# A change to a kernel

A Trainium2 kernel in raw Bass. Each change is traced through the code before it is run; then its result is given, and at the end why.

## The inputs

From the reference program:

~~~python
kernel_name = 'mk_vit_tower_d1_tok_img1024_r4_1ed54f'
~~~

The reference program's inputs, by name, type and shape:

~~~text
x: float32 [64, 3, 224, 224]
L0_tok_W: float32 [768, 256]
L0_attn_in_w: float32 [256, 256]
L0_attn_in_b: float32 [256]
L0_attn_mod_w1: float32 [256, 1024]
L0_attn_mod_b1: float32 [1024]
L0_attn_mod_w2: float32 [1024, 256]
L0_attn_mod_b2: float32 [256]
L0_attn_kernel: float32 [256, 64]
L0_attn_out_w: float32 [256, 256]
L0_attn_out_b: float32 [256]
L0_ffn_base_W: float32 [256, 256]
L0_ffn_base_b: float32 [256]
L0_ffn_shared_A: float32 [16, 256]
L0_ffn_shared_B: float32 [256, 16]
L0_ffn_routed_A: float32 [6, 16, 256]
L0_ffn_routed_B: float32 [6, 256, 16]
L0_ffn_router_W: float32 [6, 256]
L0_ffn_router_b: float32 [6]
~~~

## The kernel

This version passes the check below. Parts that the changes do not touch are left out, as marked.

~~~python
from contextlib import ExitStack
import numpy as np
import concourse.bass as bass
from concourse import mybir
F32 = mybir.dt.float32
F32R = mybir.dt.float32r
I32 = mybir.dt.int32
ACT = mybir.ActivationFunctionType
ALU = mybir.AluOpType
AX_X = mybir.AxisListType.X
P = 128
IMAGES, CHANNELS, SIDE, PATCH = 64, 3, 224, 16
GRID = SIDE // PATCH
N_TOK = GRID * GRID
FLAT = CHANNELS * PATCH * PATCH
DIM = 256
HID = 1024
# ... lines 18 to 25 left out
GROUPS = IMAGES // PAIR
GT = PAIR * N_TOK
KT = FLAT // P
DH = DIM // P
HC = HID // P
# ... lines 31 to 33 left out
BANK = 512
TILE = 128
TILES = 3
N_TILES = IMAGES * N_TOK // TILE
ROUNDS = GROUPS + 1
H_SLOTS = 12
# ... lines 40 to 46 stand in the diff
EXP2_POLY = (0.0001546734499, 0.001340038947, 0.009618036033,
             0.05550327361, 0.2402265108, 0.6931472066)
LN_STEPS = 16
GATE_STEPS = 25
EXP_STEPS = 14
# ... lines 52 to 58 stand in the diff
    done = 0
    while done < n:
# ... lines 61 to 66 left out
def tower_program(nc: bass.Bass, x_first, x_second, x_rest, tok_w, in_w, w1, w2, taps_t, out_w, base_wt,
# ... lines 68 to 70 left out
    with ctx:
        def sb(name, shape, dt=F32):
            return ctx.enter_context(nc.sbuf_tensor(name, shape, dt))
        def sem(name):
            return ctx.enter_context(nc.semaphore(name))
        def pair(name, shape):
            return sb(name + "_h", shape, F32R), sb(name + "_l", shape, F32R)
        tokw_h, tokw_l = pair("tokw", [P, KT, DIM])
        inw_h, inw_l = pair("inw", [P, DH, DIM])
        w1_h, w1_l = pair("w1", [P, DH, HID])
        w2_h, w2_l = pair("w2", [P, HC, DIM])
# ... lines 82 to 90 left out
        out_bias = sb("out_bias", [P, DIM])
# ... lines 92 to 95 left out
        patches = sb("patches", [P, KT, TILES * TILE])
        patches_h, patches_l = pair("patches", [P, KT, TILES * TILE])
        h_sb = sb("h_sb", [P, H_SLOTS, DIM])
        norm1 = sb("norm1", [P, TILES, DIM])
        norm2 = sb("norm2", [P, TILES, DIM])
# ... lines 101 to 104 left out
        gelu_h, gelu_l = pair("gelu", [P, HC, GT])
# ... lines 106 to 111 left out
        gated_h, gated_l = pair("gated", [ROUTED + 1, TILES * TILE])
        bn = sb("bn", [P, 2, TILES, 6])
        mean_var = sb("mean_var", [P, 2, TILES, 2])
        ln_tmp = sb("ln_tmp", [P, 15, 2, TILES])
        gate_small = sb("gate_small", [P, 8, TILES])
        gate_wide = sb("gate_wide", [P, 12, TILES, EXPERTS])
        y = modulated
        gated = norm1[:, :, 0:ROUTED]
        gate_cmp = norm2[:, :, :].rearrange("p t d -> p (t d)")[:, 0:2 * TILES * EXPERTS * EXPERTS]\
            .rearrange("p (c t e f) -> p c t e f", c=2, t=TILES, e=EXPERTS)
        y_sin = prod[:, :, :].rearrange("p a n -> p (a n)")[:, 0:DH * PAIR * NF]\
            .rearrange("p (m i t) -> p m i t", m=DH, i=PAIR)
        rotating = ctx.enter_context(nc.psum_tensor("rotating", [P, 3, BANK], F32))
        turn = ctx.enter_context(nc.psum_tensor("turn", [P, 2, BANK], F32))
        rows_ps = ctx.enter_context(nc.psum_tensor("rows_ps", [P, 3, BANK], F32))
        rows_flat = rows_ps[:, :, :].rearrange("p b n -> p (b n)")
# ... lines 128 to 136 stand in the diff
        out_bias_in = sem("out_bias_in")
        const_in = sem("const_in")
        patches_in = sem("patches_in")
# ... lines 140 to 142 left out
        tok_w_hi = sem("tok_w_hi")
        weight_hi = sem("weight_hi")
# ... lines 145 to 152 stand in the diff
        pe_embed = sem("pe_embed")
        pe_turn_x1 = sem("pe_turn_x1")
# ... lines 155 to 160 left out
        pe_out = sem("pe_out")
        pe_turn_x2 = sem("pe_turn_x2")
# ... lines 163 to 169 stand in the diff
        act_gelu = sem("act_gelu")
        act_gelu_hi = sem("act_gelu_hi")
# ... lines 172 to 177 left out
        dve_ln = sem("dve_ln")
        dve_norm2 = sem("dve_norm2")
        dve_x1_lo = sem("dve_x1_lo")
# ... lines 181 to 195 left out
        out_v = out.rearrange("(n p) d -> p n d", p=TILE)
        blocks = lambda w: w.rearrange("(k p) n -> p k n", p=P)
        flat_prod = prod[:, :, :].rearrange("p a n -> p (a n)")
        flat_spec = spec_y[:, :, :].rearrange("p a n -> p (a n)")
        flat_mod = modulated[:, :, :, :].rearrange("p m a t -> p (m a t)")
# ... lines 201 to 213 stand in the diff
        shared_bt_sb = flat_proj[0:RANK, 2 * DIM:3 * DIM]
        dft_wait = flat_mod[0:NF, 2 * DIM:2 * DIM + 2 * NF].rearrange("p (c f) -> p c f", c=2)
        base_wait = place(flat_prod, 0, DH, DIM)
        w1_v, w2_v = blocks(w1), blocks(w2)
        half = HID // 2
        splits = {
            "in_w": [(blocks(in_w), place(flat_proj, 0, DH, DIM), inw_h[:, :, :], inw_l[:, :, :])],
# ... lines 221 to 227 stand in the diff
            "route": [(blocks(route_w), place(flat_prod, 3 * DIM, DH, ROUTE_COLS), wide_h[:, :, DIM:WIDE],
                       wide_l[:, :, DIM:WIDE])],
            "out_w": [(blocks(out_w), place(flat_spec, 0, DH, DIM), outw_h[:, :, :], outw_l[:, :, :])],
            "routedb": [(routed_bt, flat_prod[0:ROUTED + 1, 2 * DIM:3 * DIM], routedb_h[:, :], routedb_l[:, :])],
            "base": [(blocks(base_wt), base_wait, wide_h[:, :, 0:DIM], wide_l[:, :, 0:DIM])],
# ... lines 233 to 237 left out
        def _(sp):
            def weight(n):
                for src, waiting, hi, lo in splits[n]:
# ... lines 241 to 248 stand in the diff
            def store(d):
                tiles = output_tiles(d)
                sp.wait_ge(dve_result, d + 1)
# ... lines 252 to 261 stand in the diff
            sp.dma_start(taps, taps_t).then_inc(setup_in, 16)
            sp.dma_start(tap_mats[:, 0, :], cos_tap_d).then_inc(setup_in, 16)
            sp.dma_start(tap_mats[:, 1, :], sin_tap_d).then_inc(setup_in, 16)
# ... lines 265 to 271 stand in the diff
            sp.dma_start(inverse[:, 1, :], sin_inv_d).then_inc(const_in, 16)
            sp.dma_start(rank_thr[:, :], rank_thr_d).then_inc(const_in, 16)
# ... lines 274 to 280 stand in the diff
                if i + 2 < ROUNDS:
                    load_patches(i + 2)
                if in_range(i - 3):
                    store(i - 3)
            for d in range(GROUPS - 2, ROUNDS):
                store(d)
            sp.wait_ge(result_out, 16 * ROUNDS)
        @block.gpsimd
        def _(pool):
            def split_lo(n):
                pool.wait_ge(weight_hi, ORDER.index(n) + 1)
                for src, waiting, hi, lo in splits[n]:
                    ins = pool.tensor_tensor(lo, waiting, hi.bitcast(F32), ALU.subtract)
# ... lines 294 to 311 stand in the diff
                                   gelu_h[:, 2 * j:2 * j + 2, :].bitcast(F32), ALU.subtract)\
                    .then_inc(gelu_lo_early, 1)
            def fold(g, m):
# ... lines 315 to 322 left out
                pool.tensor_tensor(folded[:, m, 0, :, 1:NF], fwd, back, ALU.add)
                pool.tensor_copy(folded[:, m, 0, :, 0:1], modulated[:, m, :, 0:1])
                pool.tensor_tensor(folded[:, m, 1, :, 1:NF], fwd, back, ALU.subtract).then_inc(pool_fold, 1)
# ... lines 326 to 334 stand in the diff
            pool.wait_ge(weight_lo, 2)
            pool.memset(folded[:, :, :, :, :], 0.0).then_inc(pad_zero, 1)
            for i in range(1, GROUPS + 1):
# ... lines 338 to 347 left out
                if i + 2 < ROUNDS:
                    patches_lo(i + 2, (0, 1))
                fold(mid, 1)
                if i + 2 < ROUNDS:
                    patches_lo(i + 2, range(2, KT))
        @block.scalar
        def _(act):
            def split_hi(n):
# ... lines 356 to 358 left out
                for src, waiting, hi, lo in splits[n]:
                    ins = act.activation(hi, waiting, ACT.Copy)
                ins.then_inc(weight_hi, 1)
            def patches_hi(r):
# ... lines 363 to 380 stand in the diff
                tiles = intake_tiles(r)
                act.wait_ge(pe_turn_x1, r + 1)
                for off, at, n in ring_spans(tiles[0] * TILE, len(tiles) * TILE, X1_RING):
                    ins = act.activation(x1_h[:, :, at:at + n], turn[:, :, off:off + n], ACT.Copy)
                ins.then_inc(act_x1_hi, 1)
            def project(g):
                for m in range(DH):
# ... lines 388 to 392 left out
                            act.wait_ge(const_in, 16 * CONST_LOADS)
                    act.activation(x_proj[:, m, :], bank(g + 1, IN[m])[:, 0:GT], ACT.Identity,
# ... lines 395 to 401 stand in the diff
                elif g > 0 and k in (4, 6):
                    act.wait_ge(gelu_lo_late, 2 * (g - 1) + k // 2 - 1)
                act.activation(gelu[:, k, :], bank(g + 1, UP[k])[:, 0:GT], ACT.Gelu,
                               bias=b1_bias[:, k:k + 1]).then_inc(act_gelu, 1)
            def gelu_hi(g, j):
                act.wait_ge(act_gelu, HC * g + 2 * j + 2)
                act.activation(gelu_h[:, 2 * j:2 * j + 2, :], gelu[:, 2 * j:2 * j + 2, :], ACT.Copy)\
                    .then_inc(act_gelu_hi, 1)
            def fold_hi(g):
                act.wait_ge(pe_turn_fold, g + 1)
                act.activation(fold_h[:, :, :], turn[0:NF, :, :], ACT.Copy).then_inc(act_fold_hi, 1)
            def y_sine(g):
                for m in range(DH):
                    act.wait_ge(pe_idft, DH * g + m + 1)
                    act.activation(y_sin[:, m], inverted[:, m, :, 1, 0:NF], ACT.Copy).then_inc(act_y_sin, 1)
            def y_hi(g):
                for m in range(DH):
                    act.wait_ge(dve_y, DH * g + m + 1)
                    for off, at, n in ring_spans(g * GT, GT, Y_RING):
                        ins = act.activation(y_h[:, m, at:at + n],
                                             y[:, m].rearrange("p i t -> p (i t)")[:, off:off + n], ACT.Copy)
                    ins.then_inc(act_y_hi, 1)
            def x2_hi(d, ps, hi):
                n = len(output_tiles(d)) * TILE
                for m in range(DH):
                    act.wait_ge(pe_turn_x2, DH * d + m + 1)
                    act.activation(hi[:, m, 0:n], ps[:, m, 0:n], ACT.Copy).then_inc(act_x2_hi, 1)
            def gated_hi(d, ps):
# ... lines 430 to 450 stand in the diff
                ins = act.activation(spec_k[:, :, img * DIM:(img + 1) * DIM],
# ... lines 452 to 461 stand in the diff
                if in_range(back):
                    fold_hi(back)
                gelu_tile(mid, 0)
                gelu_tile(mid, 1)
                gelu_hi(mid, 0)
# ... lines 467 to 472 stand in the diff
                gelu_tile(mid, 5)
                gelu_hi(mid, 2)
# ... lines 475 to 483 left out
                if i + 2 < ROUNDS:
                    patches_hi(i + 2)
                if i < GROUPS:
                    normalise(i + 1, i + 1)
                    x1_hi(i + 1)
                if in_range(back):
                    x2_hi(back, rows_ps, x2_h)
# ... lines 491 to 494 left out
            gated_hi(last - 1, turn[:, 0])
            x2_hi(last, turn, x2_h)
            x2_hi(last + 1, rotating, x1_h)
            gated_hi(last, rotating[:, 2])
# ... lines 499 to 518 stand in the diff
                for k in range(DH):
                    dve.tensor_tensor(base_wait[:, k, :], rows_ps[:, 0, k * DIM:(k + 1) * DIM], base_wait[:, k, :],
                                      ALU.add).then_inc(base_sum, 1)
            def split_w2():
                dve.wait_ge(weight_hi, ORDER.index("w2") + 1)
                for src, waiting, hi, lo in splits["w2"]:
                    ins = dve.tensor_tensor(lo, waiting, hi.bitcast(F32), ALU.subtract)
                ins.then_inc(w2_lo, 1)
            def bias_rows(n):
                return out_bias[:, :].rearrange("p (t d) -> p t d", t=1).broadcast_to([P, n, DIM])
            def keep_h(r):
                tiles = intake_tiles(r)
                if r >= 4:
# ... lines 532 to 542 stand in the diff
                    slot = tiles[1] % H_SLOTS
                    dve.tensor_tensor(h_sb[:, slot:slot + 2, :],
                                      rows_flat[:, DIM:3 * DIM].rearrange("p (t d) -> p t d", t=2),
                                      bias_rows(2), ALU.add).then_inc(dve_h, 1)
            def stats1(r):
# ... lines 548 to 562 stand in the diff
                    ins = dve.bn_stats(bn[:, which, t, :], h_sb[:, j % H_SLOTS, :])
                return ins
            def layer_norm_scales(e, stats, norms, n):
                done = [0]
                tmp = lambda c: ln_tmp[:, c, norms, 0:n]
                def link(ins, wait=True):
                    done[0] += 1
                    ins.then_inc(dve_ln, 1)
                    if wait:
                        dve.wait_ge(dve_ln, LN_STEPS * e + done[0])
                link(stats)
                mean_m2 = mean_var[:, norms, 0:n]
                link(dve.tensor_reduce(mean_m2, bn[:, norms, 0:n].rearrange("p w t (x f) -> p w t f x", x=2)
                                       [:, :, :, 1:3, :], AX_X, ALU.add), wait=False)
                diff, within, between = tmp(12), tmp(13), tmp(14)
                link(dve.tensor_tensor(diff, bn[:, norms, 0:n, 1], bn[:, norms, 0:n, 4], ALU.subtract))
                link(dve.tensor_scalar(within, mean_m2[:, :, :, 1], 1.0 / DIM, LN_EPS, ALU.mult, ALU.add),
                     wait=False)
                link(dve.scalar_tensor_tensor(out=between, in0=diff, scalar=0.25, in1=diff, op0=ALU.mult,
                                              op1=ALU.mult))
                v = tmp(2)
                link(dve.tensor_tensor(v, within, between, ALU.add))
                guess, r1, r = tmp(3), tmp(6), tmp(0)
                link(dve.tensor_scalar(guess.bitcast(I32), v.bitcast(I32), -0.5, RSQRT_MAGIC, ALU.mult, ALU.add))
                link(dve.tensor_tensor(tmp(4), guess, guess, ALU.mult))
                link(dve.scalar_tensor_tensor(out=tmp(5), in0=tmp(4), scalar=-RSQRT_K1, in1=v, op0=ALU.mult,
                                              op1=ALU.mult))
                link(dve.scalar_tensor_tensor(out=r1, in0=tmp(5), scalar=RSQRT_K1 * RSQRT_K2, in1=guess,
                                              op0=ALU.add, op1=ALU.mult))
                link(dve.tensor_scalar(tmp(7), r1, 0.375, None, ALU.mult), wait=False)
                link(dve.tensor_tensor(tmp(8), r1, r1, ALU.mult))
                link(dve.tensor_tensor(tmp(9), tmp(8), v, ALU.mult))
                link(dve.scalar_tensor_tensor(out=tmp(10), in0=tmp(9), scalar=-10.0 / 3.0, in1=tmp(9),
                                              op0=ALU.add, op1=ALU.mult))
                link(dve.scalar_tensor_tensor(out=r, in0=tmp(10), scalar=5.0, in1=tmp(7), op0=ALU.add,
                                              op1=ALU.mult))
                link(dve.scalar_tensor_tensor(out=tmp(1), in0=mean_m2[:, :, :, 0], scalar=-0.5, in1=r,
                                              op0=ALU.mult, op1=ALU.mult))
                assert done[0] == LN_STEPS
            def normalise(d, norm, which):
                for t, j in enumerate(output_tiles(d)):
                    ins = dve.tensor_scalar(norm[:, t, :], h_sb[:, j % H_SLOTS, :], ln_tmp[:, 0, which, t:t + 1],
                                            ln_tmp[:, 1, which, t:t + 1], ALU.mult, ALU.add)
                ins.then_inc(dve_norm2, 1)
            def x1_lo(r):
                tiles = intake_tiles(r)
                dve.wait_ge(act_x1_hi, r + 1)
                for off, at, n in ring_spans(tiles[0] * TILE, len(tiles) * TILE, X1_RING):
                    ins = dve.tensor_tensor(x1_l[:, :, at:at + n], turn[:, :, off:off + n],
                                            x1_h[:, :, at:at + n].bitcast(F32), ALU.subtract)
                ins.then_inc(dve_x1_lo, 1)
            def over_experts(a, n):
                return a.rearrange("p (t a) -> p t a", a=1).broadcast_to([P, n, EXPERTS])
            def gate_exp(d, rows):
# ... lines 617 to 634 left out
                link(dve.tensor_tensor(part, scaled, whole, ALU.subtract), wait=False)
# ... lines 636 to 640 left out
                link(dve.scalar_tensor_tensor(out=wide(1), in0=poly, scalar=1.0, in1=power, op0=ALU.add,
                                              op1=ALU.mult), wait=False)
                assert done[0] == EXP_STEPS
            def gate(d, rows):
# ... lines 645 to 675 left out
                dve.tensor_tensor(gated[:, 0:n, :].rearrange("p t (e r) -> p t e r", r=RANK), hidden, weight,
                                  ALU.mult).then_inc(gate_done, 1)
# ... lines 678 to 682 left out
            def modulate(g, m):
# ... lines 684 to 687 left out
                elif m == 0:
                    dve.wait_ge(const_in, 16 * CONST_LOADS)
                    dve.wait_ge(weight_lo, len(ORDER) - 1)
                dve.scalar_tensor_tensor(out=modulated[:, m, :, :].rearrange("p a t -> p (a t)"),
                                         in0=bank(g + 1, DOWN[m])[:, 0:GT], scalar=b2_bias[:, m:m + 1],
                                         in1=x_proj[:, m, :], op0=ALU.add, op1=ALU.mult).then_inc(dve_mod, 1)
            def fold_lo(g):
                dve.wait_ge(act_fold_hi, g + 1)
                dve.tensor_tensor(fold_l[:, :, :], turn[0:NF, :, :], fold_h[:, :, :].bitcast(F32),
                                  ALU.subtract).then_inc(dve_fold_lo, 1)
# ... lines 698 to 703 left out
            def imaginary_products(g):
                dve.tensor_tensor(spec_y[0:NF, 1, :], turn[0:NF, 1, :], spec_k[:, 0, :], ALU.mult)
                dve.tensor_tensor(prod[0:NF, 1, :], turn[0:NF, 0, :], spec_k[:, 1, :], ALU.mult).then_inc(dve_spec, 1)
# ... lines 707 to 712 left out
            def whole_y(g):
                for m in range(DH):
                    dve.wait_ge(act_y_sin, DH * g + m + 1)
                    dve.tensor_tensor(y[:, m, :, 0:NF], inverted[:, m, :, 0, 0:NF], y_sin[:, m], ALU.add)
                    dve.tensor_tensor(y[:, m, :, NF:N_TOK], inverted[:, m, :, 0, HALF - 1:0:-1],
                                      y_sin[:, m, :, HALF - 1:0:-1], ALU.subtract).then_inc(dve_y, 1)
# ... lines 719 to 726 left out
            def add_mixer(d, two, one):
                tiles = output_tiles(d)
# ... lines 729 to 731 left out
                dve.tensor_tensor(hs, two.rearrange("p (t d) -> p t d", t=2), hs, ALU.add).then_inc(dve_h2, 1)
                dve.wait_ge(pe_out, 2 * d + 2)
                hs = h_sb[:, slot + 2, :]
                dve.tensor_tensor(hs, one, hs, ALU.add).then_inc(dve_h2, 1)
            def x2_lo(d, ps, hi, lo):
                n = len(output_tiles(d)) * TILE
                for m in range(DH):
                    dve.wait_ge(act_x2_hi, DH * d + m + 1)
                    dve.tensor_tensor(lo[:, m, 0:n], ps[:, m, 0:n], hi[:, m, 0:n].bitcast(F32), ALU.subtract)\
                        .then_inc(dve_x2_lo, 1)
            def gated_lo(d, ps):
                n = len(output_tiles(d)) * TILE
                dve.wait_ge(act_gated_hi, d + 1)
                dve.tensor_tensor(gated_l[0:ROUTED, 0:n], ps[0:ROUTED, 0:n], gated_h[0:ROUTED, 0:n].bitcast(F32),
                                  ALU.subtract).then_inc(dve_gated_lo, 1)
            def finish(d, rows):
                tiles = output_tiles(d)
                slot, n = tiles[0] % H_SLOTS, len(tiles)
# ... lines 750 to 764 stand in the diff
                mid, back, tail = i - 1, i - 2, i - 3
                if in_range(back):
                    fold_lo(back)
                if in_range(tail):
                    gate_exp(tail, rows_ps)
                    gate(tail, rows_ps)
# ... lines 771 to 776 left out
                if in_range(tail):
                    finish(tail, rows_ps)
                if in_range(back):
# ... lines 780 to 785 stand in the diff
                if i < GROUPS:
                    stats = stats1(i + 1)
                    keep_h(i + 1)
                if in_range(back):
                    add_mixer(back, rows_ps[:, 2], bank(i, OUT)[:, 0:DIM])
                    stats = stats2(back, 1)
                layer_norm_scales(i + 1, stats, slice(0 if i < GROUPS else 1, 2 if in_range(back) else 1), 3)
                if in_range(back):
                    normalise(back, norm2, 1)
                modulate(mid, 0)
                if i < GROUPS:
                    x1_lo(i + 1)
                modulate(mid, 1)
                if in_range(back):
                    x2_lo(back, rows_ps, x2_h, x2_l)
# ... lines 801 to 813 left out
            dve.tensor_tensor(hs, rotating[:, 0].rearrange("p (t d) -> p t d", t=2), hs, ALU.add).then_inc(dve_h2, 2)
            stats2(last, 1)
            stats = stats2(last + 1, 0)
# ... lines 817 to 824 left out
            gate_exp(last, rows_ps)
            gate(last, rows_ps)
            gated_lo(last, rotating[:, 2])
            gate_exp(last + 1, turn)
            finish(last, rows_ps)
            gate(last + 1, turn)
            gated_lo(last + 1, rotating[:, 2])
            finish(last + 1, turn)
        @block.tensor
        def _(pe):
            def mm3(ps, w_h, w_l, x_h, x_l, first, last, onto_read=False):
                pe.matmul(ps, w_h, x_h, start=first, stop=False, skip_group_check=onto_read)
                pe.matmul(ps, w_h, x_l, start=False, stop=False, skip_group_check=onto_read)
                return pe.matmul(ps, w_l, x_h, start=False, stop=last, skip_group_check=onto_read)
            def embed_block(ps, high, low, t, k):
# ... lines 840 to 862 stand in the diff
                for k in range(KT):
                    ins = embed_block(rows_flat[:, t * DIM:(t + 1) * DIM], patches_h, patches_l, t, k)
                if t > 0:
# ... lines 866 to 874 stand in the diff
                pe.wait_ge(dve_norm2, d + 1)
                for m in range(DH):
                    for t in range(len(output_tiles(d))):
                        ins = pe.transpose(ps[:, m, t * TILE:(t + 1) * TILE], norm[:, t, m * P:(m + 1) * P],
                                           ident[:, :])
                    ins.then_inc(pe_turn_x2, 1)
            def spectrum_products():
                pe.wait_ge(setup_in, 16 * SETUP_LOADS)
                for c in range(2):
# ... lines 884 to 895 stand in the diff
                    for c in range(DH):
# ... lines 897 to 900 left out
            def mlp_up(g, k):
                x1 = slice((g % 2) * GT, (g % 2) * GT + GT)
# ... lines 903 to 964 left out
            def mixer_out(tile, ps):
                toks = slice((tile % Y_TILES) * TILE, (tile % Y_TILES) * TILE + TILE)
                for c in range(DH):
                    ins = mm3(ps, y_h[:, c, toks], y_l[:, c, toks], outw_h[:, c, :], outw_l[:, c, :],
                              c == 0, c == DH - 1)
                return ins
            def mixer_tiles(d, two, one):
                tiles = output_tiles(d)
                mixer_out(tiles[0], two[:, 0:DIM])
                mixer_out(tiles[1], two[:, DIM:2 * DIM]).then_inc(pe_out, 1)
                if len(tiles) == 3:
                    mixer_out(tiles[2], one).then_inc(pe_out, 1)
            first_rounds()
            pe.wait_ge(ident_in, 16)
# ... lines 979 to 990 stand in the diff
                    if back == 0:
                        pe.wait_ge(weight_lo, len(ORDER) - 1)
                    turn_fold(back)
                if in_range(tail):
# ... lines 995 to 1000 stand in the diff
                pe.wait_ge(act_in, DH * mid + 1)
# ... lines 1002 to 1004 left out
                pe.wait_ge(act_gelu, HC * mid + 1)
# ... lines 1006 to 1011 stand in the diff
                pe.wait_ge(act_gelu, HC * mid + 4)
# ... lines 1013 to 1015 left out
                if in_range(tail):
                    routed(tail, rows_ps)
                mlp_up(mid, 7)
                if in_range(tail):
# ... lines 1020 to 1025 stand in the diff
                    inverse_dft(back)
                if i < GROUPS:
# ... lines 1028 to 1033 left out
                if in_range(back):
                    pe.wait_ge(dve_y_lo, DH * back + DH)
                    mixer_tiles(back, rows_ps[:, 2], bank(i, OUT)[:, 0:DIM])
# ... lines 1037 to 1069 left out
def shape_constants():
# ... lines 1071 to 1078 left out
    earlier = np.tril(np.ones((EXPERTS, EXPERTS)), -1) * -TINY
    c32 = lambda a: np.ascontiguousarray(a, dtype=np.float32)
    return {
        "ident": c32(np.eye(P)),
        "cos_fwd": c32(fwd),
        "sin_fwd": c32(-sin[:, :NF]),
        "cos_inv": c32(np.pad(cos[:, :NF], ((0, 0), (0, 1)))),
        "sin_inv": c32(np.pad(-sin[:, :NF], ((0, 0), (0, 1)))),
        "cos_tap": c32((weight[:, None] * cos[:, :TAPS]).T),
        "sin_tap": c32((weight[:, None] * -sin[:, :TAPS]).T),
        "rank_thr": c32(np.broadcast_to(earlier, (P, TILES, EXPERTS, EXPERTS)).reshape(P, -1)),
    }
def kernel(**inputs):
    import concourse.bacc as bacc
    from concourse.bass_utils import run_bass_kernel_spmd
# ... lines 1094 to 1109 stand in the diff
        "w2": a[pre + "attn_mod_w2"],
        "taps_t": a[pre + "attn_kernel"].T,
# ... lines 1112 to 1115 left out
        "route_w": np.concatenate([a[pre + "ffn_routed_A"].reshape(ROUTED, DIM), a[pre + "ffn_router_W"]]).T,
        "routed_bt": np.concatenate([a[pre + "ffn_routed_B"].transpose(0, 2, 1).reshape(ROUTED, DIM),
                                     a[pre + "ffn_base_b"][None]]),
        "biases": np.concatenate(columns).T,
        "out_bias": np.broadcast_to(a[pre + "attn_out_b"], (P, DIM)),
        "router_bias": np.broadcast_to(a[pre + "ffn_router_b"], (P, TILES, EXPERTS)).reshape(P, -1),
        **consts,
    }
    arrays = {k: np.ascontiguousarray(v) for k, v in arrays.items()}
# ... lines 1125 to 1131 left out
~~~

## The check

Each version is built for the chip and then run in the instruction-level simulator with its race detector on. The run must end, and the outputs must be finite and agree with the reference within bounds. A version can fail by a data race, a semaphore race, a deadlock, NaN or inf, wrong values, a read of memory that it has not written, or a refusal by the build. The simulator fills memory that was never written with NaN and refuses most reads of bytes that still belong to an earlier tile.

## Change 1, to the kernel above

~~~diff
--- before.py
+++ after.py
@@ -40,7 +40,7 @@
 X1_RING = 2 * GT
 Y_TILES = 5
 Y_RING = Y_TILES * TILE
-CHUNK = 2
+CHUNKS = ((0, 1), (1, 2), (2, 4), (4, 6))
 RSQRT_MAGIC, RSQRT_K1, RSQRT_K2 = 1595932665.0, 0.703952253, 2.38924456
 TINY = 1.1754944e-38
 LOG2_E, ROUND, LEAST_EXP, EXP_BIAS, EXP_UNIT = 1.4426950408889634, 1.5 * 2.0 ** 23, -87.0, 127.0, 2.0 ** 23
@@ -52,7 +52,7 @@
 IN, UP, TURN_GATED, OUT, DOWN = (0, 1), (2, 3, 4, 5, 6, 8, 9, 10), 7, 11, (12, 13)
 USES = 14
 def intake_tiles(r):
-    return ((0, 1, 2), (3, 4))[r] if r < 2 else (3 * r - 1, 3 * r, 3 * r + 1)
+    return ((0, 1, 2, 3), (4,))[r] if r < 2 else (3 * r - 1, 3 * r, 3 * r + 1)
 def output_tiles(d):
     return tuple(range(3 * d, min(3 * d + 3, N_TILES)))
 def ring_spans(start, n, ring):
@@ -128,9 +128,9 @@
         inverted = turn[:, :, :].rearrange("p m (i x t) -> p m i x t", i=PAIR, x=2)
         def bank(i, use):
             return rotating[:, (USES * i + use) % 3]
-        tok_w_in = [sem(f"tok_w_in{n}") for n in range(KT // CHUNK)]
-        first_in = [sem(f"first_in{n}") for n in range(KT // CHUNK)]
-        second_in = sem("second_in")
+        tok_w_in = [sem(f"tok_w_in{n}") for n in range(len(CHUNKS))]
+        first_in = [sem(f"first_in{n}") for n in range(len(CHUNKS))]
+        second_in = [sem(f"second_in{n}") for n in range(len(CHUNKS))]
         weight_in = {n: sem(n + "_in") for n in ("in_w", "w1", "w2", "dft", "route", "out_w", "routedb", "base")}
         ident_in = sem("ident_in")
         setup_in = sem("setup_in")
@@ -145,8 +145,9 @@
         tok_w_lo = sem("tok_w_lo")
         weight_lo = sem("weight_lo")
         w2_lo = sem("w2_lo")
-        dve_first_lo = sem("dve_first_lo")
-        pool_first_lo = sem("pool_first_lo")
+        fifth_kept = sem("fifth_kept")
+        dve_first_norm = sem("dve_first_norm")
+        first_h = sem("first_h")
         setup_mm = sem("setup_mm")
         spectrum_ready = sem("spectrum_ready")
         base_sum = sem("base_sum")
@@ -163,7 +164,7 @@
         pe_route = sem("pe_route")
         pe_turn_gated = sem("pe_turn_gated")
         pe_ffn = sem("pe_ffn")
-        act_patches_hi = sem("act_patches_hi")
+        patches_hi_done = sem("patches_hi_done")
         act_norm1 = sem("act_norm1")
         act_x1_hi = sem("act_x1_hi")
         act_in = sem("act_in")
@@ -201,13 +202,11 @@
         flat_fold = folded[:, :, :, :, :].rearrange("p m x a t -> p (m x a t)")
         flat_proj = x_proj[:, :, :].rearrange("p m t -> p (m t)")
         flat_gelu = gelu[:, :, :].rearrange("p k t -> p (k t)")
-        flat_norm2 = norm2[:, :, :].rearrange("p t d -> p (t d)")
         place = lambda a, start, k, n: a[:, start:start + k * n].rearrange("p (k n) -> p k n", k=k)
-        tokw_wait = [place(flat_prod, 0, CHUNK, DIM), place(flat_prod, CHUNK * DIM, CHUNK, DIM),
-                     place(flat_spec, 0, CHUNK, DIM)]
+        tokw_raw = [flat_prod[:, k * DIM:(k + 1) * DIM] if k < 4 else flat_spec[:, (k - 4) * DIM:(k - 3) * DIM]
+                    for k in range(KT)]
         second_wait = h_sb[:, H_SLOTS - KT:H_SLOTS, :]
-        second_h = gelu_h[:, :, :].rearrange("p k t -> p (k t)")[:, 0:KT * DIM].rearrange("p (k t) -> p k t", k=KT)
-        second_l = gelu_l[:, :, :].rearrange("p k t -> p (k t)")[:, 0:KT * DIM].rearrange("p (k t) -> p k t", k=KT)
+        fourth_norm, fifth = norm2[:, 0, :], norm2[:, 1, :]
         taps = flat_gelu[0:TAPS, HID:HID + DIM]
         tap_mats = flat_gelu[0:TAPS, HID + DIM:HID + DIM + 2 * NF].rearrange("p (c f) -> p c f", c=2)
         shared_a_sb = flat_fold[0:RANK, 2 * DIM:3 * DIM]
@@ -221,7 +220,7 @@
             "w1": [(w1_v[:, 0, :], flat_gelu[:, 0:HID], w1_h[:, 0, :], w1_l[:, 0, :]),
                    (w1_v[:, 1, 0:half], flat_mod[:, 0:half], w1_h[:, 1, 0:half], w1_l[:, 1, 0:half]),
                    (w1_v[:, 1, half:HID], flat_fold[:, 0:half], w1_h[:, 1, half:HID], w1_l[:, 1, half:HID])],
-            "w2": [(w2_v[:, 0:3, :], place(flat_norm2, 0, 3, DIM), w2_h[:, 0:3, :], w2_l[:, 0:3, :]),
+            "w2": [(w2_v[:, 0:3, :], place(flat_gelu, HID + DIM + DIM + 3 * DIM, 3, DIM), w2_h[:, 0:3, :], w2_l[:, 0:3, :]),
                    (w2_v[:, 3:5, :], place(flat_spec, 2 * DIM, 2, DIM), w2_h[:, 3:5, :], w2_l[:, 3:5, :]),
                    (w2_v[:, 5:8, :], place(flat_gelu, HID + DIM + DIM, 3, DIM), w2_h[:, 5:8, :], w2_l[:, 5:8, :])],
             "dft": [(None, dft_wait, dft_h[:, :, 0:NF], dft_l[:, :, 0:NF])],
@@ -241,8 +240,7 @@
                     sp.dma_start(waiting, src).then_inc(weight_in[n], 16)
             def load_patches(r):
                 if r == 2:
-                    sp.wait_ge(pool_first_lo, KT // 2)
-                    sp.wait_ge(dve_first_lo, KT // 2)
+                    sp.wait_ge(pe_embed, 2)
                 else:
                     sp.wait_ge(pool_patches_lo, KT * (r - 2))
                 sp.dma_start(patches[:, :, :], x_rest[r - 2]).then_inc(patches_in, 16)
@@ -252,10 +250,9 @@
                 slot = tiles[0] % H_SLOTS
                 sp.dma_start(out_v[:, tiles[0]:tiles[-1] + 1, :], h_sb[:, slot:slot + len(tiles), :])\
                     .then_inc(result_out, 16)
-            for n in range(KT // CHUNK):
-                ks = slice(n * CHUNK, (n + 1) * CHUNK)
-                sp.dma_start(patches[:, ks, :], x_first[:, ks, :]).then_inc(first_in[n], 16)
-            sp.dma_start(second_wait, x_second).then_inc(second_in, 16)
+            for n, (k0, k1) in enumerate(CHUNKS):
+                sp.dma_start(patches[:, k0:k1, :], x_first[:, k0:k1, :]).then_inc(first_in[n], 16)
+                sp.dma_start(second_wait[:, k0:k1, :], x_second[:, k0:k1, :]).then_inc(second_in[n], 16)
             sp.dma_start(ident[:, :], ident_d).then_inc(ident_in, 16)
             sp.dma_start(out_bias[:, :], out_bias_d).then_inc(out_bias_in, 16)
             weight("in_w")
@@ -265,7 +262,6 @@
             sp.dma_start(shared_a_sb, shared_a).then_inc(setup_in, 16)
             sp.dma_start(shared_bt_sb, shared_bt).then_inc(setup_in, 16)
             weight("w1")
-            load_patches(2)
             weight("w2")
             sp.dma_start(biases[:, :], biases_d).then_inc(const_in, 16)
             sp.dma_start(inverse[:, 0, :], cos_inv_d).then_inc(const_in, 16)
@@ -274,7 +270,9 @@
             sp.dma_start(router_bias[:, :], router_bias_d).then_inc(const_in, 16)
             sp.dma_start(dft_wait[:, 0, :], cos_fwd_d).then_inc(weight_in["dft"], 16)
             sp.dma_start(dft_wait[:, 1, :], sin_fwd_d).then_inc(weight_in["dft"], 16)
-            sp.wait_ge(tok_w_lo, KT // CHUNK)
+            load_patches(2)
+            sp.wait_ge(tok_w_lo, KT)
+            sp.wait_ge(pe_embed, 4)
             for n in ("route", "out_w", "routedb", "base"):
                 weight(n)
             for i in range(1, GROUPS + 1):
@@ -294,18 +292,14 @@
                 ins.then_inc(weight_lo, 1)
             def patches_lo(r, ks):
                 for k in ks:
-                    pool.wait_ge(act_patches_hi, KT * r + k + 1)
+                    pool.wait_ge(patches_hi_done, KT * (r - 2) + k + 1)
                     pool.tensor_tensor(patches_l[:, k, :], patches[:, k, :], patches_h[:, k, :].bitcast(F32),
                                        ALU.subtract).then_inc(pool_patches_lo, 1)
-            def first_rounds_lo():
-                for k in range(0, KT, 2):
-                    pool.wait_ge(act_patches_hi, k + 1)
-                    pool.tensor_tensor(patches_l[:, k, :], patches[:, k, :], patches_h[:, k, :].bitcast(F32),
-                                       ALU.subtract).then_inc(pool_first_lo, 1)
-                for k in range(0, KT, 2):
-                    pool.wait_ge(act_patches_hi, KT + k + 1)
-                    pool.tensor_tensor(second_l[:, k, :], second_wait[:, k, :], second_h[:, k, :].bitcast(F32),
-                                       ALU.subtract).then_inc(pool_first_lo, 1)
+            def tokw_lo():
+                for k in range(KT):
+                    pool.wait_ge(tok_w_hi, k + 1)
+                    pool.tensor_tensor(tokw_l[:, k, :], tokw_raw[k], tokw_h[:, k, :].bitcast(F32), ALU.subtract)\
+                        .then_inc(tok_w_lo, 1)
             def gelu_lo(g, j):
                 pool.wait_ge(act_gelu_hi, 4 * g + j + 1)
                 pool.tensor_tensor(gelu_l[:, 2 * j:2 * j + 2, :], gelu[:, 2 * j:2 * j + 2, :],
@@ -326,9 +320,9 @@
             pool.memset(gated_h[ROUTED:ROUTED + 1, :].bitcast(F32), 1.0).then_inc(ones_row, 1)
             pool.memset(gated_l[ROUTED:ROUTED + 1, :].bitcast(F32), 0.0).then_inc(ones_row, 1)
             pool.wait_ge(ones_row, 2)
-            first_rounds_lo()
+            tokw_lo()
             split_lo("in_w")
-            pool.wait_ge(dve_ln, 2 * LN_STEPS)
+            pool.wait_ge(dve_ln, LN_STEPS)
             split_lo("w1")
             patches_lo(2, range(KT))
             pool.wait_ge(setup_mm, 2 + DH)
@@ -363,18 +357,17 @@
                 act.wait_ge(patches_in, 16 * (r - 1))
                 act.wait_ge(pe_embed, 2 * r)
                 for k in range(KT):
-                    act.activation(patches_h[:, k, :], patches[:, k, :], ACT.Copy).then_inc(act_patches_hi, 1)
+                    act.activation(patches_h[:, k, :], patches[:, k, :], ACT.Copy).then_inc(patches_hi_done, 1)
             def normalise(r, e):
                 act.wait_ge(dve_ln, LN_STEPS * (e + 1))
-                which = 1 if r == 1 else 0
-                for t in range(len(intake_tiles(r))):
-                    if r == 0:
-                        ps = rows_ps[:, t, 0:DIM]
-                    elif r == 1:
-                        ps = rotating[:, t, 0:DIM]
-                    else:
-                        ps = rows_flat[:, t * DIM:(t + 1) * DIM]
-                    ins = act.activation(norm1[:, t, :], ps, ACT.Identity, bias=ln_tmp[:, 1, which, t:t + 1],
+                if r == 0:
+                    rows = [(norm1[:, t, :], rows_ps[:, t, 0:DIM], 0, t) for t in range(2)]
+                elif r == 1:
+                    rows = [(norm1[:, 0, :], fifth, 1, 0)]
+                else:
+                    rows = [(norm1[:, t, :], rows_flat[:, t * DIM:(t + 1) * DIM], 0, t) for t in range(TILES)]
+                for dst, src, which, t in rows:
+                    ins = act.activation(dst, src, ACT.Identity, bias=ln_tmp[:, 1, which, t:t + 1],
                                          scale=ln_tmp[:, 0, which, t:t + 1])
                 ins.then_inc(act_norm1, 1)
             def x1_hi(r):
@@ -395,7 +388,7 @@
                                    bias=in_bias[:, m:m + 1]).then_inc(act_in, 1)
             def gelu_tile(g, k):
                 act.wait_ge(pe_w1, HC * g + k + 1)
-                if g == 0 and k == 0:
+                if g == 0 and k == 3:
                     act.wait_ge(w2_lo, 1)
                 if g > 0 and k in (0, 2):
                     act.wait_ge(gelu_lo_early, 2 * (g - 1) + k // 2 + 1)
@@ -430,21 +423,17 @@
                 n = len(output_tiles(d)) * TILE
                 act.wait_ge(pe_turn_gated, d + 1)
                 act.activation(gated_h[0:ROUTED, 0:n], ps[0:ROUTED, 0:n], ACT.Copy).then_inc(act_gated_hi, 1)
-            for n in range(KT // CHUNK):
-                ks = slice(n * CHUNK, (n + 1) * CHUNK)
-                act.dma_start(tokw_wait[n], blocks(tok_w)[:, ks, :]).then_inc(tok_w_in[n], 16)
-            for n in range(KT // CHUNK):
-                ks = slice(n * CHUNK, (n + 1) * CHUNK)
-                act.wait_ge(tok_w_in[n], 16)
-                act.activation(tokw_h[:, ks, :], tokw_wait[n], ACT.Copy).then_inc(tok_w_hi, 1)
-                act.wait_ge(first_in[n], 16)
-                for k in range(n * CHUNK, (n + 1) * CHUNK):
-                    act.activation(patches_h[:, k, :], patches[:, k, :], ACT.Copy).then_inc(act_patches_hi, 1)
-            act.wait_ge(second_in, 16)
-            for k in range(KT):
-                act.activation(second_h[:, k, :], second_wait[:, k, :], ACT.Copy).then_inc(act_patches_hi, 1)
+            for n, (k0, k1) in enumerate(CHUNKS):
+                for k in range(k0, k1):
+                    act.dma_start(tokw_raw[k], blocks(tok_w)[:, k, :]).then_inc(tok_w_in[n], 16)
+            for n, (k0, k1) in enumerate(CHUNKS):
+                act.wait_ge(tok_w_in[n], 16 * (k1 - k0))
+                for k in range(k0, k1):
+                    act.activation(tokw_h[:, k, :], tokw_raw[k], ACT.Copy).then_inc(tok_w_hi, 1)
             split_hi("in_w")
             split_hi("w1")
+            act.wait_ge(pe_embed, 4)
+            act.activation(fifth, rotating[:, 1, 0:DIM], ACT.Copy).then_inc(fifth_kept, 1)
             normalise(0, 0)
             act.wait_ge(setup_mm, 2)
             for img in range(PAIR):
@@ -452,10 +441,7 @@
                                      rotating[0:NF, 2, :].rearrange("p (c n) -> p c n", c=2), ACT.Copy)
             ins.then_inc(spectrum_ready, 1)
             x1_hi(0)
-            normalise(1, 1)
-            x1_hi(1)
             split_hi("w2")
-            patches_hi(2)
             for i in range(1, GROUPS + 1):
                 mid, back, tail = i - 1, i - 2, i - 3
                 project(mid)
@@ -467,6 +453,9 @@
                 gelu_tile(mid, 2)
                 gelu_tile(mid, 3)
                 gelu_tile(mid, 4)
+                if i == 1:
+                    normalise(1, 1)
+                    x1_hi(1)
                 if in_range(tail):
                     gated_hi(tail, bank(i, TURN_GATED))
                 gelu_hi(mid, 1)
@@ -499,20 +488,10 @@
             gated_hi(last + 1, rotating[:, 2])
         @block.vector
         def _(dve):
-            def first_rounds_lo():
-                for n in range(KT // CHUNK):
-                    ks = slice(n * CHUNK, (n + 1) * CHUNK)
-                    dve.wait_ge(tok_w_hi, n + 1)
-                    dve.tensor_tensor(tokw_l[:, ks, :], tokw_wait[n], tokw_h[:, ks, :].bitcast(F32),
-                                      ALU.subtract).then_inc(tok_w_lo, 1)
-                    for k in range(n * CHUNK + 1, (n + 1) * CHUNK, 2):
-                        dve.wait_ge(act_patches_hi, k + 1)
-                        dve.tensor_tensor(patches_l[:, k, :], patches[:, k, :], patches_h[:, k, :].bitcast(F32),
-                                          ALU.subtract).then_inc(dve_first_lo, 1)
-                for k in range(1, KT, 2):
-                    dve.wait_ge(act_patches_hi, KT + k + 1)
-                    dve.tensor_tensor(second_l[:, k, :], second_wait[:, k, :], second_h[:, k, :].bitcast(F32),
-                                      ALU.subtract).then_inc(dve_first_lo, 1)
+            def patches_hi(r):
+                dve.wait_ge(patches_in, 16 * (r - 1))
+                for k in range(KT):
+                    dve.tensor_copy(patches_h[:, k, :], patches[:, k, :]).then_inc(patches_hi_done, 1)
             def base_sums():
                 dve.wait_ge(setup_mm, 2 + DH)
                 dve.wait_ge(weight_in["base"], 16)
@@ -532,11 +511,13 @@
                     dve.wait_ge(result_out, 16 * (r - 3))
                 if r == 0:
                     dve.wait_ge(out_bias_in, 16)
-                    dve.wait_ge(pe_embed, 2)
+                    dve.wait_ge(act_norm1, 1)
                     dve.tensor_tensor(h_sb[:, 0:3, :], rows_ps[:, :, 0:DIM], bias_rows(3), ALU.add)
+                    dve.tensor_tensor(h_sb[:, 3, :], rotating[:, 0, 0:DIM], out_bias[:, :], ALU.add)\
+                        .then_inc(first_h, 1)
                 elif r == 1:
-                    dve.wait_ge(pe_embed, 4)
-                    dve.tensor_tensor(h_sb[:, 3:5, :], rotating[:, 0:2, 0:DIM], bias_rows(2), ALU.add)
+                    dve.wait_ge(fifth_kept, 1)
+                    dve.tensor_tensor(h_sb[:, 4, :], fifth, out_bias[:, :], ALU.add)
                 else:
                     slot = tiles[0] % H_SLOTS
                     dve.tensor_tensor(h_sb[:, slot, :], rows_flat[:, 0:DIM], out_bias[:, :], ALU.add)
@@ -548,15 +529,20 @@
                 for t in range(len(intake_tiles(r))):
                     if r == 0:
                         dve.wait_ge(pe_embed, 2)
-                        ps = rows_ps[:, t, 0:DIM]
+                        ps = rows_ps[:, t, 0:DIM] if t < 3 else rotating[:, 0, 0:DIM]
+                        sums = bn[:, t // 2, t % 2, :]
                     elif r == 1:
-                        dve.wait_ge(pe_embed, 4)
-                        ps = rotating[:, t, 0:DIM]
+                        ps, sums = fifth, bn[:, 1, 0, :]
                     else:
                         dve.wait_ge(pe_embed, 2 * r + (2 if t == 2 else 1))
-                        ps = rows_flat[:, t * DIM:(t + 1) * DIM]
-                    ins = dve.bn_stats(bn[:, 1 if r == 1 else 0, t, :], ps)
+                        ps, sums = rows_flat[:, t * DIM:(t + 1) * DIM], bn[:, 0, t, :]
+                    ins = dve.bn_stats(sums, ps)
                 return ins
+            def first_norms():
+                for dst, ps, t in ((norm1[:, 2, :], rows_ps[:, 2, 0:DIM], 0), (fourth_norm, rotating[:, 0, 0:DIM], 1)):
+                    ins = dve.tensor_scalar(dst, ps, ln_tmp[:, 0, 1, t:t + 1], ln_tmp[:, 1, 1, t:t + 1],
+                                            ALU.mult, ALU.add)
+                ins.then_inc(dve_first_norm, 1)
             def stats2(d, which):
                 dve.wait_ge(dve_h2, 2 * d + 2)
                 for t, j in enumerate(output_tiles(d)):
@@ -750,15 +736,15 @@
                 dve.wait_ge(pe_ffn, d + 1)
                 hs = h_sb[:, slot:slot + n, :]
                 dve.tensor_tensor(hs, rows[:, 0:n, 0:DIM], hs, ALU.add).then_inc(dve_result, 1)
-            first_rounds_lo()
+            stats = stats1(0)
+            layer_norm_scales(0, stats, slice(0, 2), 2)
+            first_norms()
             keep_h(0)
-            stats = stats1(0)
-            layer_norm_scales(0, stats, slice(0, 1), 3)
+            x1_lo(0)
+            patches_hi(2)
             keep_h(1)
             stats = stats1(1)
-            layer_norm_scales(1, stats, slice(1, 2), 2)
-            x1_lo(0)
-            x1_lo(1)
+            layer_norm_scales(1, stats, slice(1, 2), 1)
             split_w2()
             base_sums()
             for i in range(1, GROUPS + 1):
@@ -780,6 +766,8 @@
                     spectrum_of_y(back)
                 for j in range(0 if i == 1 else 2, 4):
                     gelu_lo(mid, j)
+                    if i == 1 and j == 1:
+                        x1_lo(1)
                 if in_range(back):
                     whole_y(back)
                     y_lo(back)
@@ -840,23 +828,22 @@
                 toks = slice(t * TILE, (t + 1) * TILE)
                 return mm3(ps, high[:, k, toks], low[:, k, toks], tokw_h[:, k, :], tokw_l[:, k, :],
                            k == 0, k == KT - 1)
+            def first_block(ps, tiles, t, k):
+                return pe.matmul(ps[:, 0:DIM], tiles[:, k, t * TILE:(t + 1) * TILE], tokw_raw[k],
+                                 start=k == 0, stop=k == KT - 1)
             def first_rounds():
-                for k in range(KT):
-                    pe.wait_ge(tok_w_lo, k // CHUNK + 1)
-                    if k % 2 == 0:
-                        pe.wait_ge(pool_first_lo, k // 2 + 1)
-                    else:
-                        pe.wait_ge(dve_first_lo, k // 2 + 1)
-                    for t in range(3):
-                        ins = embed_block(rows_ps[:, t, 0:DIM], patches_h, patches_l, t, k)
+                for n, (k0, k1) in enumerate(CHUNKS):
+                    pe.wait_ge(tok_w_in[n], 16 * (k1 - k0))
+                    pe.wait_ge(first_in[n], 16)
+                    for k in range(k0, k1):
+                        for t in range(3):
+                            first_block(rows_ps[:, t], patches, t, k)
+                        if k == k0:
+                            pe.wait_ge(second_in[n], 16)
+                        ins = first_block(rotating[:, 0], second_wait, 0, k)
                 ins.then_inc(pe_embed, 2)
                 for k in range(KT):
-                    if k % 2 == 0:
-                        pe.wait_ge(pool_first_lo, KT // 2 + k // 2 + 1)
-                    else:
-                        pe.wait_ge(dve_first_lo, KT // 2 + k // 2 + 1)
-                    for t in range(2):
-                        ins = embed_block(rotating[:, t, 0:DIM], second_h, second_l, t, k)
+                    ins = first_block(rotating[:, 1], second_wait, 1, k)
                 ins.then_inc(pe_embed, 2)
             def embed(r, t):
                 pe.wait_ge(pool_patches_lo, KT * (r - 1))
@@ -866,9 +853,12 @@
                     ins.then_inc(pe_embed, 1)
             def turn_x1(r):
                 pe.wait_ge(act_norm1, r + 1)
+                if r == 0:
+                    pe.wait_ge(dve_first_norm, 1)
                 for m in range(DH):
                     for t in range(len(intake_tiles(r))):
-                        ins = pe.transpose(turn[:, m, t * TILE:(t + 1) * TILE], norm1[:, t, m * P:(m + 1) * P],
+                        rows = norm1[:, t] if t < 3 else fourth_norm
+                        ins = pe.transpose(turn[:, m, t * TILE:(t + 1) * TILE], rows[:, m * P:(m + 1) * P],
                                            ident[:, :])
                 ins.then_inc(pe_turn_x1, 1)
             def turn_x2(d, ps, norm):
@@ -884,12 +874,13 @@
                     pe.matmul(rotating[0:NF, 2, c * DIM:(c + 1) * DIM], tap_mats[:, c, :], taps, start=True, stop=True)\
                         .then_inc(setup_mm, 1)
             def shared_products():
+                pe.wait_ge(first_h, 1)
                 for k in range(DH):
                     pe.matmul(rows_ps[:, 0, k * DIM:(k + 1) * DIM], shared_a_sb[:, k * P:(k + 1) * P],
                               shared_bt_sb, start=True, stop=True).then_inc(setup_mm, 1)
             def project(g):
                 x1 = slice((g % 2) * GT, (g % 2) * GT + GT)
-                pe.wait_ge(dve_x1_lo, g + 2)
+                pe.wait_ge(dve_x1_lo, g + 2 if g > 0 else 1)
                 for m in range(DH):
                     if m == 1 and g > 0:
                         pe.wait_ge(dve_mod, DH * g - 1)
@@ -979,12 +970,10 @@
             spectrum_products()
             turn_x1(0)
             shared_products()
-            pe.wait_ge(dve_x1_lo, 1)
-            turn_x1(1)
             for i in range(1, GROUPS + 1):
                 mid, back, tail = i - 1, i - 2, i - 3
                 if i == 1:
-                    pe.wait_ge(weight_lo, 2)
+                    pe.wait_ge(weight_lo, 1)
                     pe.wait_ge(spectrum_ready, 1)
                 project(mid)
                 if in_range(back):
@@ -995,6 +984,9 @@
                     base_route(tail, rows_ps, x2_h, x2_l)
                 if in_range(mid - 1):
                     pe.wait_ge(dve_mod, DH * mid)
+                if i == 1:
+                    pe.wait_ge(weight_lo, 2)
+                    pe.wait_ge(fifth_kept, 1)
                 mlp_up(mid, 0)
                 if in_range(back):
                     dft(back)
@@ -1006,6 +998,8 @@
                 mlp_up(mid, 3)
                 pe.wait_ge(act_gelu, HC * mid + 2)
                 mlp_up(mid, 4)
+                if i == 1:
+                    turn_x1(1)
                 pe.wait_ge(act_gelu, HC * mid + 3)
                 if in_range(tail):
                     turn_gated(tail, bank(i, TURN_GATED))
@@ -1020,6 +1014,7 @@
                     pe.wait_ge(dve_result, tail + 1)
                 if i == 1:
                     pe.wait_ge(base_sum, DH)
+                    pe.wait_ge(tok_w_lo, KT)
                 if i < GROUPS:
                     embed(i + 1, 0)
                 if in_range(back):
@@ -1094,16 +1089,15 @@
     a = {k: np.asarray(v) for k, v in inputs.items()}
     x = a["x"].reshape(IMAGES, CHANNELS, GRID, PATCH, GRID, PATCH).transpose(0, 1, 3, 5, 2, 4)
     x = x.reshape(IMAGES * N_TOK, KT, P)
-    def intake(r):
-        tiles = intake_tiles(r)
-        return x[tiles[0] * TILE:(tiles[-1] + 1) * TILE].transpose(2, 1, 0)
+    def tiles_of(first, last):
+        return x[first * TILE:(last + 1) * TILE].transpose(2, 1, 0)
     consts = shape_constants()
     pre = "L0_"
     columns = [a[pre + k].reshape(-1, P) for k in ("attn_in_b", "attn_mod_b2", "attn_mod_b1")]
     arrays = {
-        "x_first": intake(0),
-        "x_second": intake(1),
-        "x_rest": np.stack([intake(r) for r in range(2, ROUNDS)]),
+        "x_first": tiles_of(0, 2),
+        "x_second": tiles_of(3, 4),
+        "x_rest": np.stack([tiles_of(intake_tiles(r)[0], intake_tiles(r)[-1]) for r in range(2, ROUNDS)]),
         "tok_w": a[pre + "tok_W"],
         "in_w": a[pre + "attn_in_w"],
         "w1": a[pre + "attn_mod_w1"],
~~~

### Trace

1. The hunks, in order.
- `CHUNK` becomes `CHUNKS`, four k-ranges.
- `intake_tiles`: round 0 takes tiles 0..3, round 1 tile 4.
- Semaphores: `tok_w_in`, `first_in`, `second_in` become lists of 4. New are `fifth_kept`, `dve_first_norm`, `first_h`; `act_patches_hi` becomes `patches_hi_done`.
- Views: `tokw_raw[k]` in `prod` and `spec_y`; `fourth_norm`, `fifth` are `norm2[:, 0]`, `norm2[:, 1]`.
- The first `w2` staging piece moves from `norm2` to `flat_gelu`.
- SP: `load_patches(2)` waits `pe_embed` 2 and is issued later; chunked loads; `tok_w_lo` KT and `pe_embed` 4 precede the last weights.
- Pool: renumbered `patches_lo`, new `tokw_lo`, `dve_ln` wait lowered.
- ACT: `normalise` rewritten; the `w2_lo` wait moves from k == 0 to k == 3; per-k `tok_w` loads; copy into `fifth`; `normalise(1, 1)` and `x1_hi(1)` move into trip 1.
- DVE: `patches_hi(2)`, `keep_h`, `stats1`, `first_norms`, new opening order, `x1_lo(1)` in trip 1.
- PE: fp32 `first_block` into `rows_ps` banks 0..2 and `rotating` banks 0, 1; waits in `turn_x1`, `shared_products`, `project`, trip 1.
- Host: `tiles_of`.

2. Shapes. KT = 768/128 = 6, DH = 2, HC = 8. `N_TILES` = 64·196/128 = 98. `X1_RING = 2 * GT` and `bank(...)[:, 0:GT]` within 512 columns fit PAIR = 2, GT = 392. Round 0 gives 512 tokens, which fills `turn[:, m, 0:512]` exactly and covers group 0's 392. `x_first` stays [128, 6, 384] and `x_second` [128, 6, 256], matching `patches` and `second_wait`. `flat_gelu` has 8·392 = 3136 columns. The new `w2` piece starts at 1024+256+256+768 = 2304 and ends at 3072, beside the third piece at 1536..2304. In bounds and disjoint.

3. Load counts. `tok_w_in[n]` gets one DMA per k: 16, 16, 32, 32, and ACT and PE both wait `16 * (k1 - k0)`, the full count. `first_in[n]` and `second_in[n]` get one DMA each. `tok_w_hi` and `tok_w_lo` each reach 6; SP and PE wait KT = 6. `patches_hi_done` gets 6 from DVE for r = 2. ACT then supplies 7..12 for r = 3, behind `pe_embed` ≥ 6, which follows `pool_patches_lo` ≥ 6 and so all DVE increments. Counts agree.

4. Staging reuse. `route`, `routedb`, `base` land in `prod` and `out_w` in `flat_spec` 0..512, over `tokw_raw`. PE now reads `tokw_raw` directly; SP's `tok_w_lo` ≥ 6 and `pe_embed` ≥ 4 cover Pool, ACT and PE. `patches` is overwritten after `pe_embed` ≥ 2, the last first-round read. Both close.

5. Moved `w2_lo` wait. `gelu[:, k]` covers columns 392k..392(k+1). Tiles 0..2 span 0..1176: the `w1` piece (0..1024) and `taps` (1024..1280). PE's `weight_lo` ≥ 2 before `mlp_up(0, 0)` and `spectrum_ready` precede `pe_w1`, which ACT waits on. Tile 3 spans 1176..1568 and is the first to reach 1536, where the wait now stands. The boundary is exact.

6. PSUM banks in the opening, which the Trainium skill's page "PSUM — Partial Sum Buffer" guards by bank, reads against reads included. `rows_ps` banks 0, 1: DVE `stats1(0)`, then ACT `normalise(0, 0)` after `dve_ln` ≥ 16, then DVE `keep_h(0)` after `act_norm1` ≥ 1, then PE `shared_products` after `first_h`. Bank 2 and `rotating` bank 0 are read by DVE alone. `rotating` bank 1 is read by ACT after `pe_embed` ≥ 4. PE writes it while DVE reads bank 0, a different bank.

7. Trip 1 banks: `bank(1, use)` = (14+use) % 3. IN[0] gives bank 2, IN[1] bank 0, UP[0] bank 1. Bank 2 waits `spectrum_ready`. Bank 0 is last read by `keep_h(0)`, covered by `first_h`. Bank 1 waits `fifth_kept`. Ordered.

8. `ln_tmp` and `bn` under the new indices. Round 0 writes `bn[:, t // 2, t % 2]`, four entries, scaled with `slice(0, 2), 2`. ACT reads (which 0, t 0..1), DVE reads (which 1, t 0..1), matching tiles 0, 1, 2, 3. Round 1 rewrites `ln_tmp[:, :, 1, 0]` after `first_norms` read it; the `fifth_kept` and `dve_ln` waits lie between. Trip 1 runs `layer_norm_scales(2, stats, slice(0, 1), 3)`, which leaves which = 1 alone, and ACT's `normalise(1, 1)` reads round 1's values. `bn[:, 0, 2]` is written by `stats1(2)` before use. `bn_stats` on `fifth` follows the `fifth_kept` wait in `keep_h(1)`.

9. `norm1` and `norm2`. `normalise(1, 1)` rewrites `norm1[:, 0]` after `x1_hi(0)` saw `pe_turn_x1` ≥ 1. `norm2` is next written by DVE `normalise(0, norm2, 1)` in trip 2, after `x1_lo(1)`, which follows ACT's read of `fifth`. Closed by that chain.

10. Can PE's `turn_x1(1)` overwrite `turn` under DVE's `x1_lo(0)`? The line `pe.wait_ge(dve_x1_lo, 1)` was removed, but `project(0)` now waits `dve_x1_lo` ≥ 1 earlier in PE's stream. ACT's `x1_hi(1)` writes ring columns 512..640, outside group 0's 0..392 read by `mlp_up`. `project(1)` waits 3, supplied by `x1_lo(2)` in trip 1.

11. Deadlock check in trip 1. ACT `gelu_tile(0, 3)` needs `w2_lo`, from DVE `split_w2`, which follows `patches_hi(2)` (SP load, `pe_embed` 2) and ACT `split_hi("w2")`, both earlier. DVE `base_sums` needs `setup_mm` 4 and the `base` load, available after `first_h` and `pe_embed` 4. ACT `normalise(1, 1)` needs `dve_ln` 32, reached before DVE's loop. PE `turn_x1(1)` follows `mlp_up(0, 4)` and needs `act_norm1` 2, after `gelu_tile(0, 4)`, which needs `pe_w1` ≥ 5: UP indices 0..4 are issued before it. DVE `x1_lo(1)` follows `gelu_lo(0, 1)`, needing `act_gelu_hi` ≥ 2, and `act_x1_hi` 2, which ACT issues just before `gelu_hi(0, 1)`. The rest of `mlp_up` is left out. The printed waits form no cycle.

12. Semaphore mixing. `act_norm1`, `act_x1_hi`, `dve_x1_lo`, `pe_turn_x1` keep their order 0, 1, 2. Pool's `dve_ln` ≥ 16 is a single-producer wait.

13. `h_sb`. Slots 0..4 are written by `keep_h(0)`, `keep_h(1)`; `second_wait` is slots 6..11, read by PE until `pe_embed` 4. `keep_h(2)` writes slots 5..7 after `stats1(2)` waits `pe_embed` ≥ 5. `first_h` rides on the second instruction of `keep_h(0)`; the same page calls the VectorE queue strict FIFO, and that covers the bank 0 read.

14. Operands. `first_block` has both operands fp32 in SBUF, 128×128 stationary and 256 moving columns, one group per bank with `start=k == 0`. DVE `tensor_copy` into F32R `patches_h` mirrors DVE's writes of F32R low halves, and `patches_l` is the exact remainder either way. Each DVE instruction has at most one PSUM input.

15. Weighing. No fault is certain from the printed lines. The riskiest new access is `turn_x1(1)` overwriting `turn` mid-trip, closed by `pe.wait_ge(dve_x1_lo, g + 2 if g > 0 else 1)`; next is the `gelu` overwrite of `w2` staging, closed by the k == 3 wait. A residual data race is the most likely failure, but the version should pass.

Verdict before the run: it passes the check (chance of passing: 77 in 100).

### Result

The version passed the check. It also gave the right result on a Trainium2 chip.

## Why change 1 passed

A near version failed with a data race:

~~~text
PsumBankConflict: PSUM bank conflict (core 0): Activation READ(rows_ps) and the earlier DVE READ(rows_ps) both use PSUM bank 5, partitions 0-31, and nothing orders them: the earlier instruction is DVE instruction #22 and engine Activation is only synchronized with DVE instructions through #19.
Prior Instruction I-3211 : DVE TensorTensor wait:S[out_bias_in]>=16 out=[dt.float32@h_sb_set:[[3072, 128], [1, 768]]] in=[dt.float32@rows_ps_set:[[1536, 128], [512, 3], [1, 256]], dt.float32@out_bias_set:[[256, 128], [0, 3], [1, 256]]] op=AluOpType.add 
[cut]
~~~

From that version to this one:

~~~diff
--- before.py
+++ after.py
@@ -512,4 +512,5 @@
                 if r == 0:
                     dve.wait_ge(out_bias_in, 16)
+                    dve.wait_ge(act_norm1, 1)
                     dve.tensor_tensor(h_sb[:, 0:3, :], rows_ps[:, :, 0:DIM], bias_rows(3), ALU.add)
                     dve.tensor_tensor(h_sb[:, 3, :], rotating[:, 0, 0:DIM], out_bias[:, :], ALU.add)\
~~~

In the rewritten opening, as before it, ScalarE's `normalise(0, 0)` and VectorE's `keep_h(0)` both read the first embedding out of PSUM. ScalarE reads `rows_ps[:, t, 0:DIM]` for t in 0..1 once `dve_ln` reaches 16. VectorE, after `first_norms()`, reads `rows_ps[:, :, 0:DIM]`, all three banks, for `h_sb[:, 0:3, :]`. The `dve_ln` wait orders ScalarE only after `layer_norm_scales(0, ...)`, not against what VectorE issues later.

The rule is in the Trainium skill's page "PSUM — Partial Sum Buffer": two engines on one bank and quadrant at once collide, reads against reads included. The message agrees. The line `dve.wait_ge(act_norm1, 1)` holds that add until ScalarE's last read has finished. It does not deadlock: `dve_ln` reaches 16 before VectorE arrives there, ScalarE's earlier `pe_embed` wait needs only loads and matmuls, and the run ended.

The near version lacks that line. Its message names I-3211, the add into `h_sb` that waits only on `out_bias_in`, as DVE instruction #22, while Activation is synchronized only through #19. The Activation read is `normalise(0, 0)`: four `bn_stats` and the 15 further instructions of `layer_norm_scales(0, ...)` make #19 the one that brings `dve_ln` to 16, and the two of `first_norms()` make the add #22. In the kernel before the change, `keep_h(0)` ran ahead of `stats1(0)`, so ScalarE's `dve_ln` wait came after that read; the reordering removed that protection.

The trace in hindsight. Step 6 decided it: it chained `stats1(0)`, `normalise(0, 0)`, `keep_h(0)` "after `act_norm1` ≥ 1" and `shared_products`, under the read-against-read bank rule. Step 15 ranked `turn_x1(1)` and the `w2` staging as riskiest and left out this bank pair, the one the near version broke. Step 2 inferred PAIR = 2, whose defining line is left out, and from it GT = 392, and step 5 rests on that. Step 11 rested on the left-out rest of `mlp_up` and on the left-out body of VectorE's `gelu_lo`, step 14 on analogy for the F32R copy. The pass settles the deadlock, residual race and build doubts for this run.

To carry over. When a change reorders an engine's opening sequence, list every PSUM bank that both ScalarE and VectorE read and find the semaphore that orders each pair of reads, since a wait that covered one of them may now come before it.
